# A change to a kernel

A Trainium2 kernel in raw Bass. Each change is traced through the code before it is run; then its result is given, and at the end why.

## The inputs

From the reference program:

~~~python
kernel_name = 'mk_prb_d2_jaxref_r8_28e499'
~~~

The reference program's inputs, by name, type and shape:

~~~text
L0_attn_x: float32 [32, 256, 128]
L0_attn_rms_w: float32 [128]
L0_attn_in_proj: float32 [128, 512]
L0_attn_conv_w: float32 [256, 4]
L0_attn_conv_b: float32 [256]
L0_attn_x_proj: float32 [256, 40]
L0_attn_dt_w: float32 [8, 256]
L0_attn_dt_b: float32 [256]
L0_attn_A_log: float32 [256, 16]
L0_attn_D: float32 [256]
L0_attn_out_proj: float32 [256, 128]
L0_ffn_Wr: float32 [128, 8]
L0_ffn_br: float32 [8]
L0_ffn_W1: float32 [8, 128, 512]
L0_ffn_b1: float32 [8, 512]
L0_ffn_W2: float32 [8, 512, 128]
L0_ffn_b2: float32 [8, 128]
L1_attn_Wq_down: float32 [128, 1024]
L1_attn_Wk_down: float32 [128, 1024]
L1_attn_Wv_down: float32 [128, 1024]
L1_attn_Wq_up_c: float32 [64, 4]
L1_attn_Wq_up_e: float32 [64, 4]
L1_attn_Wk_up_c: float32 [64, 4]
L1_attn_Wk_up_e: float32 [64, 4]
L1_attn_Wv_up: float32 [64, 8]
L1_attn_Wc: float32 [128, 128]
L1_ffn_wg: float32 [128, 128]
L1_ffn_we: float32 [128, 128, 128]
~~~

## The kernel

This version passes the check below. Parts that the changes do not touch are left out, as marked.

~~~python
from contextlib import ExitStack
import numpy as np
import concourse.bass as bass
from concourse import mybir
F32 = mybir.dt.float32
BF16 = mybir.dt.bfloat16
ALU = mybir.AluOpType
ACT = mybir.ActivationFunctionType
AX = mybir.AxisListType
P = 128
NTOK = 32 * 256
NT = NTOK // P
D = 128
L = 256
EPS = 1e-5
T0 = 512
J0 = T0 // P
IT0 = NTOK // T0
HALF = 2
S = 16
RANK = 8
E0 = 8
FB = 4
# ... lines 24 to 27 left out
        self.sem, self.per = sem, per
    def at(self, c, k):
        return c * self.per + (2 * self.per + k)
def layer0(nc, ctx, t, dram, b_d):
    def sb(name, shape, dt=F32):
        return ctx.enter_context(nc.sbuf_tensor(name, shape, dt))
    def signal(name, per):
# ... lines 35 to 42 stand in the diff
    A = sb("A", [P, HALF, S]); Dp = sb("Dp", [P, HALF]); outproj = sb("outproj", [P, HALF, D])
# ... lines 44 to 50 stand in the diff
    hi = sb("hi", [3 * S, T0], BF16); rest = sb("rest", [3 * S, T0]); mid = sb("mid", [3 * S, T0], BF16)
    dtB = sb("dtB", [P, T0])
# ... lines 53 to 61 left out
    hT = sb("hT", [P, 2, FB, T0])
    dA = ctx.enter_context(nc.psum_tensor("dA", [P, HALF, T0], F32))
    UP = [ctx.enter_context(nc.psum_tensor(f"UP{i}", [P, 512], F32)) for i in range(2)]
    DN = ctx.enter_context(nc.psum_tensor("DN", [P, 512], F32))
    Cp = [ctx.enter_context(nc.psum_tensor(f"Cp{i}", [P, 512], F32)) for i in range(2)]
    FRO = ctx.enter_context(nc.psum_tensor("FRO", [P, 512], F32))
# ... lines 68 to 72 left out
    hi_done = signal("hi_done", 1); mid_done = signal("mid_done", 1); sp_done = signal("sp_done", 3)
    relu_done = signal("relu_done", E0 * FB); da_ready = signal("da_ready", 2 * S)
    conv_step = signal("conv_step", 8); gate_step = signal("gate_step", 15); z_done = signal("z_done", 2)
    xi_done = signal("xi_done", 1); rest_done = signal("rest_done", 1); cc_done = signal("cc_done", 1)
# ... lines 77 to 87 stand in the diff
        (rmsw[:], dram["L0_attn_rms_w"].rearrange("(p a) -> p a", a=1)),
        (inproj[:], dram["L0_attn_in_proj"]),
        (ident[:], dram["c_ident"]), (identb[:], dram["c_identb"]), (sel[:].rearrange("p a b -> p (a b)"), dram["c_sel"]),
        (tri8[:], dram["c_tri8"]), (split[:], dram["c_split"]),
        (convw[:], dram["L0_attn_conv_w"].rearrange("(h p) k -> p h k", p=P)),
        (convb[:], dram["L0_attn_conv_b"].rearrange("(h p) -> p h", p=P)),
        (dtb[:], dram["L0_attn_dt_b"].rearrange("(h p) -> p h", p=P)),
        (dtw[DT_AT:DT_AT + RANK, :], dram["L0_attn_dt_w"]),
        (A[:], dram["L0_attn_A_log"].rearrange("(h p) s -> p h s", p=P)),
        (Dp[:], dram["L0_attn_D"].rearrange("(h p) -> p h", p=P)),
# ... lines 98 to 115 stand in the diff
            fore(s, 1, 1)
        with eng.Fori(0, IT0 // 2 - 1) as i:
            for k in range(2):
                it, par = i * 2 + (1 + k), 1 - k
                for s in range(S):
                    slot(s, it, par)
                    fore(s, it + 1, 1 - par)
        for s in range(S):
            slot(s, IT0 - 1, 1, final=True)
        end(IT0 - 1, 1)
# ... lines 126 to 138 stand in the diff
            src = b_d[par if k < S // 2 else 1 - par]
            if k == S // 2:
                sp.wait_ge(b_stored.sem, b_stored.at(it + 1, 16))
                sp.sem_inc(sp_paced, 1)
            sp.wait_ge(dbx_ready.sem, dbx_ready.at(it, 2 * k - 2))
            pair = 2 * k % S
            sp.dma_start(Bs[:, k % 2], src[pair:pair + 2, :].unsqueeze(0).to_broadcast([P, 2, T0])).then_inc(b_loaded[k % 2].sem, 16)
        def slot(s, it, par, first=False, final=False):
            if s % 2 == 1 and not (final and s + 3 >= S):
                load_b((s + 3) // 2, it, par)
        def fore(s, n, q):
            if s == 9:
                sp.wait_ge(dt_copied.sem, dt_copied.at(n, 1))
                sp.dma_start(b_d[q], dtB[B_AT:B_AT + S, :]).then_inc(b_stored.sem, 16)
        def start():
# ... lines 154 to 166 stand in the diff
                pe.wait_ge(xT_copied.sem, xT_copied.at(it + 1, 1))
            for f in blocks:
                k = e * FB + f
                pe.wait_ge(relu_done.sem, relu_done.at(it, k - 1))
                nc.tensor.matmul(UP[k % 2][:], W1[:, e % E0, f * P:(f + 1) * P], xnT[:, q, :], start=True, stop=True).then_inc(upf.sem, 1)
        def down(e, it, tiles):
            if tiles[0] == 0:
                pe.wait_ge(relu_done.sem, relu_done.at(it, (e + 1) * FB))
                pe.wait_ge(acc_done.sem, acc_done.at(it, e))
# ... lines 176 to 181 left out
        def output(it, par, last_one=False):
            if not last_one:
                pe.wait_ge(gT_copied.sem, gT_copied.at(it + 1, 1))
            pe.wait_ge(yz_done.sem, yz_done.at(it, 1))
            for j in range(J0):
                nc.tensor.matmul(FRO[:, j * P:(j + 1) * P], gT[:, par, :], b2[:, j, :], start=True, stop=False)
                for h in range(HALF):
                    last = nc.tensor.matmul(FRO[:, j * P:(j + 1) * P], y[:, par, h, j * P:(j + 1) * P], outproj[:, h, :],
                                            start=False, stop=(h == 1))
            last.then_inc(outf.sem, 1)
        def make_c(s, it, par):
            q = par if s < S else 1 - par
            if s == S:
                pe.wait_ge(cc_done.sem, cc_done.at(it + 1, 1))
# ... lines 196 to 201 stand in the diff
            more_up = not (final and s == S - 2)
            if s % 2 == 1:
                down(s // 2, it, range(0, 2))
            elif more_up:
# ... lines 206 to 214 left out
        def fore(s, n, q):
            if s == 1:
                pe.wait_ge(xn_ready.sem, xn_ready.at(n, 2))
                pe.wait_ge(gT_copied.sem, gT_copied.at(n - 1, 1))
                pe.wait_ge(x_done.sem, x_done.at(n - 2, 1))
# ... lines 220 to 256 left out
                nc.tensor.matmul(FRO[:], dtw[DT_AT:DT_AT + RANK, h * P:(h + 1) * P], dtB[DT_AT:DT_AT + RANK, :], start=True, stop=True).then_inc(front.sem, 1)
            elif s == 11:
# ... lines 259 to 276 stand in the diff
                act.wait_ge(delta_done.sem, delta_done.at(it + 1, 1))
            act.wait_ge(scan_done.sem, scan_done.at(it, s))
            for h in range(HALF):
                nc.scalar.activation(dA[:, h, :].rearrange("p (b l) -> p b l", l=L)[:, :, 1:L],
                                     delta[:, q, h, :].rearrange("p (b l) -> p b l", l=L)[:, :, 1:L],
                                     ACT.Exp, scale=A[:, h, s % S:s % S + 1]).then_inc(da_ready.sem, 1)
        def relus(e, it, blocks):
            for f in blocks:
                k = e * FB + f
                act.wait_ge(upf.sem, upf.at(it, k + 1))
                if f == 0:
                    act.wait_ge(downf.sem, downf.at(it, e - 1))
                nc.scalar.activation(hT[:, e % 2, f, :], UP[k % 2][:], ACT.Relu, bias=b1[:, e % E0, f:f + 1]).then_inc(relu_done.sem, 1)
        def start():
            relus(E0, -1, range(FB))
            make_da(S, -1, 1)
        def slot(s, it, par, first=False, final=False):
            ups = s % 2 == 0 and not (final and s == S - 2)
            if ups:
                relus(s // 2 + 1, it, range(0, 2))
# ... lines 297 to 300 left out
        def fore(s, n, q):
            if s == 2:
                act.wait_ge(upf.sem, upf.at(n - 2, E0 * FB))
                act.wait_ge(front.sem, front.at(n, 1))
                nc.scalar.copy(xnT[:, q, :], FRO[:]).then_inc(xT_copied.sem, 1)
            elif s == 3:
                act.wait_ge(front.sem, front.at(n, 2))
                nc.scalar.copy(xrT[:], FRO[:]).then_inc(xT_copied.sem, 1)
# ... lines 309 to 320 left out
            elif s == 9:
                act.wait_ge(front.sem, front.at(n, 8))
                act.wait_ge(b_stored.sem, b_stored.at(n - 1, 16))
                nc.scalar.copy(dtB[B_AT:DT_AT + RANK, :], FRO[B_AT:DT_AT + RANK, :]).then_inc(dt_copied.sem, 1)
                nc.scalar.copy(hi[:], FRO[0:3 * S, :]).then_inc(hi_done.sem, 1)
            elif s == 10:
                act.wait_ge(rest_done.sem, rest_done.at(n, 1))
                act.wait_ge(cc_done.sem, cc_done.at(n - 1, 1))
                nc.scalar.copy(mid[:], rest[:]).then_inc(mid_done.sem, 1)
            elif s == 12:
                act.wait_ge(outf.sem, outf.at(n - 2, 1))
                act.wait_ge(front.sem, front.at(n, 11))
                nc.scalar.copy(gT[:, q, :], FRO[0:J0 * E0, 0:P]).then_inc(gT_copied.sem, 1)
                act.wait_ge(u_done.sem, u_done.at(n, 2))
                nc.scalar.activation(soft[:], u[:], ACT.Abs).then_inc(sp_done.sem, 1)
                act.wait_ge(sp_done.sem, sp_done.at(n, 1))
                nc.scalar.activation(soft[:], soft[:], ACT.Exp, scale=-1.0).then_inc(sp_done.sem, 1)
# ... lines 338 to 349 stand in the diff
        def make_dbx(s, it, par):
# ... lines 351 to 355 left out
            pool.wait_ge(scan_done.sem, scan_done.at(it, s - 1))
            nc.gpsimd.tensor_tensor(dBx[:, s % 2], dx[:, q], Bs[:, k % 2, s % 2, :].unsqueeze(1).to_broadcast([P, HALF, T0]),
                                    ALU.mult).then_inc(dbx_ready.sem, 1)
        def slot(s, it, par, first=False, final=False):
            if not (final and s + 1 >= S):
                make_dbx(s + 1, it, par)
        def fore(s, n, q):
            def wide(v):
# ... lines 364 to 369 stand in the diff
                pool.wait_ge(xn_ready.sem, xn_ready.at(n, 1))
                nc.gpsimd.tensor_tensor(XN[:], XR[:], wide(rstd), ALU.mult).then_inc(xn_ready.sem, 1)
            elif s == 1:
                pool.wait_ge(xn_ready.sem, xn_ready.at(n, 2))
                nc.gpsimd.tensor_tensor(XR[:], XN[:], wide(rrms), ALU.mult).then_inc(xn_ready.sem, 1)
            elif s == 2:
                pool.wait_ge(x_done.sem, x_done.at(n - 2, 1))
                pool.sem_inc(paced, 1)
# ... lines 378 to 386 left out
        pipeline(fore, lambda: make_dbx(S, -1, 1), slot, lambda it, par: None, pool)
# ... lines 388 to 405 stand in the diff
        nc.vector.tensor_scalar(convb[:], convb[:], 0.5, None, ALU.mult)
# ... lines 407 to 410 left out
        def add(s, it, par):
            if s == 0:
                dve.wait_ge(y_init.sem, y_init.at(it, 1))
            dve.wait_ge(prod_done.sem, prod_done.at(it, s + 1))
            dve.wait_ge(add_done.sem, add_done.at(it, s))
            nc.vector.tensor_tensor(y[:, par], y[:, par], H[:, s % 2], ALU.add).then_inc(add_done.sem, 1)
        def close(it, par):
            add(S - 1, it, par)
            dve.wait_ge(add_done.sem, add_done.at(it, S))
            nc.vector.tensor_tensor(y[:, par], y[:, par], zs[:, par], ALU.mult).then_inc(yz_done.sem, 1)
        def store(it, par):
            dve.wait_ge(outf.sem, outf.at(it, 1))
# ... lines 423 to 428 stand in the diff
            if e == 0:
                dve.wait_ge(xn_ready.sem, xn_ready.at(it, 4))
            for j in range(J0):
                last = nc.vector.scalar_tensor_tensor(FF[:, par, j, :], DN[:, j * P:(j + 1) * P], gate[:, par, j, e:e + 1],
                                                      FF[:, par, j, :], ALU.mult, ALU.add)
            last.then_inc(acc_done.sem, 1)
        def slot(s, it, par, first=False, final=False):
            dve.wait_ge(da_ready.sem, da_ready.at(it, 2 * s + 2))
            dve.wait_ge(dbx_ready.sem, dbx_ready.at(it, s + 1))
            dve.wait_ge(add_done.sem, add_done.at(it, s - 1))
            nc.vector.tensor_tensor_scan(H[:, s % 2].rearrange("p h t -> p (h t)"), dA[:].rearrange("p h t -> p (h t)"),
                                         dBx[:, s % 2].rearrange("p h t -> p (h t)"), 0.0, ALU.mult, ALU.add).then_inc(scan_done.sem, 1)
# ... lines 441 to 449 left out
            dve.wait_ge(scan_done.sem, scan_done.at(it, s + 1))
            dve.wait_ge(cready.sem, cready.at(it, s + 1))
            nc.vector.tensor_tensor(H[:, s % 2], H[:, s % 2], Cp[s % 2][:].unsqueeze(1).to_broadcast([P, HALF, T0]), ALU.mult).then_inc(prod_done.sem, 1)
        def end(it, par):
# ... lines 454 to 463 left out
        def fore(s, n, q):
# ... lines 465 to 469 left out
            if s == 4 or s == 6:
                b = (s - 4) // 2
                dve.wait_ge(front.sem, front.at(n, 3 + 2 * b))
                src, dst = seqs(FRO[:]), seqs(xch[:, b, :])
# ... lines 474 to 488 left out
            elif s == 8:
# ... lines 490 to 493 left out
                nc.vector.tensor_tensor(lg[:], lg[:], over(g4[:, 0, :]), ALU.subtract).then_inc(gate_step.sem, 1)
            elif s == 9:
# ... lines 496 to 503 left out
                tri = tri8[:].rearrange("p (e o) -> p e o", o=E0).unsqueeze(1).to_broadcast([P, J0, E0, E0])
# ... lines 505 to 519 left out
            elif s == 12:
# ... lines 521 to 523 left out
                nc.vector.scalar_tensor_tensor(soft[:], one_w[:], -1.0, soft[:], ALU.add, ALU.subtract).then_inc(log_step.sem, 1)
                dve.wait_ge(log_step.sem, log_step.at(n, 2))
                nc.vector.scalar_tensor_tensor(u[:], u[:], 0.0, soft[:], ALU.max, ALU.subtract).then_inc(log_step.sem, 1)
            elif s == 13:
                dve.wait_ge(sp_done.sem, sp_done.at(n, 3))
                nc.vector.scalar_tensor_tensor(lnw[:], one_w[:], 1.0, lnw[:], ALU.is_gt, ALU.mult).then_inc(log_step.sem, 1)
# ... lines 530 to 537 stand in the diff
GROUPS = 4
HG = HEADS // GROUPS
TERMS = ((0, 0), (0, 1), (0, 2), (1, 0), (1, 1), (2, 0))
KQ = len(TERMS) * DH
# ... lines 542 to 577 stand in the diff
    def signal(name, per):
        return Signal(ctx.enter_context(nc.semaphore(name)), per)
    def sem(name):
# ... lines 581 to 590 stand in the diff
    XN = sb("XN2", [P, 2, J1, D]); XM = sb("XM2", [P, J1, D]); xnT = sb("xnT2", [P, L])
    t1 = sb("t1", [P, 2, L]); t2 = sb("t2", [P, 2, L]); QK = sb("QK", [P, 2, L]); R1 = sb("R1", [P, 2, L])
    SPL = sb("SPL", [P, 3, 2, L], BF16)
# ... lines 594 to 596 left out
    PT = sb("PT", [P, 2, 1536])
# ... lines 598 to 603 left out
    SS = [ctx.enter_context(nc.psum_tensor(f"SS{i}", [P, 1536], F32)) for i in range(2)]
# ... lines 605 to 613 left out
    top = signal("top", 4); rope = signal("rope", 2); route = signal("route", 13); max_done = signal("max_done", 8)
    nm_step = signal("nm_step", 4); epi = signal("epi", 4); x_upd = signal("x_upd", 1)
    xn_ready = signal("xn_ready1", 2); rest = signal("rest1", 3); v_placed = signal("v_placed", 1)
# ... lines 617 to 641 stand in the diff
        def do(piece, *args):
            if piece is not None:
                piece(*args)
        def step(c, par, normed=True, fronted=True, passed1=True, passed2=True, closed=True):
# ... lines 646 to 695 left out
        step(NSEQ - 1, 1, normed=False, fronted=False, passed1=False)
# ... lines 697 to 703 stand in the diff
        sp.wait_ge(stat_step, 1)
        sp.sem_inc(xn_stored.sem, 32)
        sp.sem_inc(parts_out.sem, 32)
        for half in range(2):
            sp.sem_inc(parts_in[half].sem, 2 * 16 * 12)
        sp.sem_inc(nm_out.sem, 32)
        sp.sem_inc(nm_in.sem, 32)
        def norm(c, par):
            sp.wait_ge(xn_ready.sem, xn_ready.at(c, 2))
            sp.dma_start(xn_d.rearrange("(i p) d -> p i d", p=P)[:, bass.ds(c * J1, J1), :], XN[:, par]).then_inc(xn_stored.sem, 16)
            sp.dma_start(WE[:, bass.ds(c * (E1 // NSEQ), E1 // NSEQ), :],
                         dram["L1_ffn_we"].rearrange("e d f -> d e f")[:, bass.ds(c * (E1 // NSEQ), E1 // NSEQ), :]).then_inc(we_loaded, 16)
            sp.dma_start(y_d.rearrange("(p c r) d -> p c (r d)", p=P, c=NSEQ)[:, bass.ds(c, 1), :],
                         zeros[:].unsqueeze(1)).then_inc(yzero, 16)
        def load(half, c, par):
            sp.wait_ge(p2.sem, p2.at(c - 2, 2 * half + 2))
            heads = slice(half * HEADS // 2, (half + 1) * HEADS // 2)
            src = parts_d[par].rearrange("(h d) (r q t) -> d r q h t", d=DH, r=3, q=2)
            for n, term in enumerate(TERMS):
                for q, dst in enumerate((QS, KS)):
                    sp.dma_start(dst[par][DH * n:DH * n + DH, heads, :], src[:, term[q], q, heads, :]).then_inc(parts_in[half].sem, 16)
# ... lines 725 to 743 left out
        schedule(sp, norm=norm, front=front, split=split, pass1=pass1, maxima=maxima)
# ... lines 745 to 747 left out
        sp.wait_ge(yzero, 16 * NSEQ)
    @block.tensor
    def _(pe):
# ... lines 751 to 768 stand in the diff
            if k == 0:
# ... lines 770 to 827 left out
        def values(g, c, par):
# ... lines 829 to 834 left out
            for j in range(HG):
                h, rows = HG * g + j, slice(32 * j, 32 * j + DH + 1)
# ... lines 837 to 884 left out
    @block.scalar
# ... lines 886 to 901 stand in the diff
        def front(k, c, par):
            if k == 0:
                act.wait_ge(fr_x.sem, fr_x.at(c, 1))
                act.wait_ge(fr_rot.sem, fr_rot.at(c - 1, 1))
                nc.scalar.copy(xnT[:], FR[:, 0:L]).then_inc(xT_done.sem, 1)
            elif k == 1:
# ... lines 908 to 910 left out
                nc.scalar.copy(VN[:, par], vg[:, :, 0, :, :]).then_inc(v_done.sem, 1)
        def split(k, c, par):
# ... lines 913 to 915 left out
            nc.scalar.copy(SPL[:, k], (QK if k == 0 else R1)[:]).then_inc(part_done.sem, 1)
        def maxima(c, par):
            act.wait_ge(fr_nm.sem, fr_nm.at(c, 1))
            act.wait_ge(nm_out.sem, nm_out.at(c - 1, 16))
            nc.scalar.copy(NMT[:], FRb[0:3 * HEADS, 0:L]).then_inc(nm_copied.sem, 1)
        def pass2(g, c, par):
            act.wait_ge(p2.sem, p2.at(c, g + 1))
            act.wait_ge(pv.sem, pv.at(c, g - 1))
            nc.scalar.activation(PT[:, g % 2, :], SS[0][:], ACT.Exp, scale=SCALE).then_inc(exp_done.sem, 1)
        def values(g, c, par):
            if g % 2 == 1:
# ... lines 927 to 929 left out
                nc.scalar.copy(OSB[:, 2 * k:2 * k + 2, :], OT[:]).then_inc(ot_copied.sem, 1)
        def epilogue(k, c, par):
            if k == 2:
                act.wait_ge(fr_y.sem, fr_y.at(c, 1))
                act.wait_ge(fr_wc.sem, fr_wc.at(c - 1, 1))
                nc.scalar.copy(yT[:], FR[:, 0:L]).then_inc(yT_done.sem, 1)
        schedule(act, front=front, split=split, maxima=maxima, pass2=pass2, values=values, epilogue=epilogue)
    @block.gpsimd
    def _(pool):
# ... lines 939 to 945 stand in the diff
        for i in range(2):
            nc.gpsimd.memset(V[i][:], 1.0).then_inc(poolset, 1)
        pool.wait_ge(stat_step, 12)
        def norm(c, par):
# ... lines 950 to 953 left out
            nc.gpsimd.tensor_tensor(XM[:], X[:, bass.ds(c * J1, J1), :], wide(mean), ALU.subtract).then_inc(xn_ready.sem, 1)
            pool.wait_ge(xn_ready.sem, xn_ready.at(c, 1))
            nc.gpsimd.tensor_tensor(XN[:, par], XM[:], wide(rstd), ALU.mult).then_inc(xn_ready.sem, 1)
        def split(k, c, par):
            if k == 0:
# ... lines 959 to 961 left out
                nc.gpsimd.tensor_tensor(R1[:], QK[:], SPL[:, 0], ALU.subtract).then_inc(rest.sem, 1)
            else:
                pool.wait_ge(part_done.sem, part_done.at(c, 2))
                nc.gpsimd.tensor_tensor(SPL[:, 2], R1[:], SPL[:, 1], ALU.subtract).then_inc(rest.sem, 1)
        def pass2(g, c, par):
            if g == 0:
                pool.wait_ge(v_done.sem, v_done.at(c, 1))
                pool.wait_ge(pv.sem, pv.at(c - 2, GROUPS))
                pool.sem_inc(pool_paced, 1)
                nc.gpsimd.tensor_copy(V[par][:, :, :, 0:DH], VN[:, par]).then_inc(v_placed.sem, 1)
        schedule(pool, norm=norm, split=split, pass2=pass2)
    @block.vector
    def _(dve):
        for s in (top, rope, route, max_done, nm_step, epi, x_upd):
            dve.sem_inc(s.sem, 2 * s.per)
        nc.vector.memset(OT[:], 0.0)
# ... lines 978 to 984 stand in the diff
            dve.wait_ge(route.sem, route.at(c, k))
        def front(k, c, par):
            fr = FR[:].rearrange("p (q t) -> p q t", q=2)
            tiles = bass.ds(c * J1, J1)
            wide = lambda v: v[:].unsqueeze(1).to_broadcast([P, 2, L])
            if k == 1:
# ... lines 991 to 993 left out
                dve.sem_inc(paced, 1)
# ... lines 995 to 997 left out
                dve.sem_inc(paced, 1)
                for j in range(J1):
                    nc.vector.max_index(ix[:, j, :], mx[:, j, :], FR[:, (2 * j + 1) * P:(2 * j + 2) * P]).then_inc(top.sem, 1)
            elif k == 2:
                dve.wait_ge(fr_qk.sem, fr_qk.at(c, 1))
                dve.wait_ge(rest.sem, rest.at(c - 1, 1))
                nc.vector.tensor_tensor(t1[:], fr, wide(cos), ALU.mult).then_inc(rope.sem, 1)
            elif k == 3:
                dve.wait_ge(fr_rot.sem, fr_rot.at(c, 1))
                nc.vector.tensor_tensor(t2[:], fr, wide(sin), ALU.mult).then_inc(rope.sem, 1)
# ... lines 1008 to 1013 left out
            elif k >= 4:
# ... lines 1015 to 1022 left out
                if j == J1 - 1:
                    nc.vector.tensor_copy(LG[:, tiles, :], mx[:, :, 0:2])
                    nc.vector.tensor_copy(LOC[:, tiles, :], loc[:]).then_inc(route.sem, 1)
        def pass1(g, c, par):
# ... lines 1027 to 1029 left out
            nc.vector.tensor_reduce(NM[:, 0, HG * g:HG * g + HG], SS[1][:, 0:512].rearrange("p (h k) -> p h k", h=HG),
                                    AX.X, ALU.max, negate=True).then_inc(max_done.sem, 1)
# ... lines 1032 to 1060 left out
def experts1(nc, ctx, t, dram, scratch, out):
    def sb(name, shape, dt=F32):
        return ctx.enter_context(nc.sbuf_tensor(name, shape, dt))
    def sem(name):
        return ctx.enter_context(nc.semaphore(name))
    X, ident, WE, carry, iota = t["X"], t["ident"], t["WE"], t["carry"], t["iota"]
# ... lines 1067 to 1235 left out
def constants():
# ... lines 1237 to 1254 left out
    cos, sin = np.ones((HEADS, DH, L), np.float32), np.zeros((HEADS, DH, L), np.float32)
# ... lines 1256 to 1259 left out
    c["c_maskq"], c["c_maskk"] = np.tile(q, (1, HG)).astype(bf16), np.tile(q.T, (1, HG)).astype(bf16)
    c["c_tri"] = np.triu(np.ones((P, P), np.float32)).astype(bf16)
    c["c_iota"] = np.tile(np.arange(P, dtype=np.float32), (P, 1))
# ... lines 1263 to 1267 left out
def build(nc, dram, out):
    def scr(name, shape, dt):
        return nc.dram_tensor(name, shape, dt, kind="Internal").ap()
    scratch = {
# ... lines 1272 to 1274 left out
        "nm": [scr(f"s_nm{i}", [3 * HEADS, L], BF16) for i in range(2)],
    }
    with ExitStack() as ctx:
# ... lines 1278 to 1284 stand in the diff
                 LG=sb("LG", [P, NT, 2]), LOC=sb("LOC", [P, NT, 2]), iota=sb("iota", [P, P]))
        with ExitStack() as c1:
            layer1(nc, c1, t, dram, scratch)
# ... lines 1288 to 1293 left out
def kernel(**inputs):
# ... lines 1295 to 1299 left out
    arrays, dram = {}, {}
    for name, a in given.items():
        arrays[f"in_{name}"] = a
        dram[name] = nc.dram_tensor(f"in_{name}", a.shape, mybir.dt.from_np(a.dtype), kind="ExternalInput").ap()
# ... lines 1304 to 1307 left out
~~~

## The check

Each version is built for the chip and then run in the instruction-level simulator with its race detector on. The run must end, and the outputs must be finite and agree with the reference within bounds. A version can fail by a data race, a semaphore race, a deadlock, NaN or inf, wrong values, a read of memory that it has not written, or a refusal by the build. The simulator fills memory that was never written with NaN and refuses most reads of bytes that still belong to an earlier tile. The race detector takes semaphore waits and drains, with what follows from them, as order. Queue order serves between TensorE's matmuls and transposes, except in the row-tile case below; on another engine it does not order a compute instruction's write after an earlier compute instruction's read, whatever the distance. It also counts as data races, when nothing orders them, two engines on one PSUM bank and 32-partition quadrant, reads included; two matmuls from different row tiles of one tiling mode into one bank and quadrant; and two Pool instructions in which different Q7 cores both read or both write the same 16 partitions, the cores being counted from each operand's start partition. A wait on an engine's compute instruction covers its earlier compute instructions. Most reads of SBUF or PSUM bytes last written under another tensor's name are refused, padding included.

## Change 1, to the kernel above

~~~diff
--- before.py
+++ after.py
@@ -35,8 +35,9 @@
         return Signal(ctx.enter_context(nc.semaphore(name)), per)
     def sem(name):
         return ctx.enter_context(nc.semaphore(name))
-    X = t["X"]
-    ident, identb = t["ident"], t["identb"]
+    XC, XT = 6, (NT - J0) // 6
+    X, stats = t["X"], t["stats"]
+    ident, identb, wvg = t["ident"], t["identb"], t["wvg"]
     inproj = sb("inproj", [P, 4 * P]); rmsw = sb("rmsw", [P, 1])
     convw = sb("convw", [P, HALF, 4]); convb = sb("convb", [P, HALF])
     xproj = sb("xproj", [P, HALF, 104]); dtw = sb("dtw", [P, HALF * P]); dtb = sb("dtb", [P, HALF])
@@ -44,7 +45,7 @@
     Wr = sb("Wr", [P, E0]); br = sb("br", [P, E0]); W1 = sb("W1", [P, E0, FB * P]); b1 = sb("b1", [P, E0, FB])
     W2 = sb("W2", [P, E0, FB, D]); b2 = sb("b2", [J0 * E0, J0, D])
     sel = sb("sel", [3 * S, S, P], BF16); tri8 = sb("tri8", [P, E0 * E0]); split = sb("split", [P, 2])
-    stats = sb("stats", [P, NT, 6]); mean = sb("mean", [P, NT]); rstd = sb("rstd", [P, NT]); rrms = sb("rrms", [P, NT])
+    mean = sb("mean", [P, NT]); rstd = sb("rstd", [P, NT]); rrms = sb("rrms", [P, NT])
     q1 = sb("q1", [P, NT]); q2 = sb("q2", [P, NT])
     XN = sb("XN", [P, J0, D]); XR = sb("XR", [P, J0, D]); xrT = sb("xrT", [P, T0])
     xch = sb("xch", [P, HALF, T0]); xi = sb("xi", [P, HALF, T0]); th = sb("th", [P, HALF, T0]); tz = sb("tz", [P, HALF, T0])
@@ -77,11 +78,12 @@
     u_done = signal("u_done", 2); log_step = signal("log_step", 4); delta_done = signal("delta_done", 1)
     scan_done = signal("scan_done", S); prod_done = signal("prod_done", S)
     add_done = signal("add_done", S); acc_done = signal("acc_done", E0); yz_done = signal("yz_done", 1)
-    x_done = signal("x_done", 1)
+    x_done = signal("x_done", 1); restat = signal("restat", 1)
     xn_ready = signal("xn_ready", 4); dbx_ready = signal("dbx_ready", S); y_init = signal("y_init", 1)
     dx_done = signal("dx_done", 1)
     b_stored = signal("b_stored", 16); b_loaded = [signal(f"b_loaded{i}", 16 * S // 4) for i in range(2)]
-    loaded = sem("loaded"); xloaded = sem("xloaded"); zeroed = sem("zeroed"); stat_step = sem("stat_step")
+    wloaded = sem("wloaded"); dloaded = sem("dloaded"); wT = sem("wT"); wTc = sem("wTc"); wE = sem("wE"); stat_step2 = sem("stat_step2")
+    root_done2 = sem("root_done2"); loaded = sem("loaded"); xloaded = [sem(f"xloaded{i}") for i in range(XC + 1)]; zeroed = sem("zeroed"); stat_step = sem("stat_step")
     root_done = sem("root_done"); prep = sem("prep"); aexp = sem("aexp"); paced = sem("paced0"); sp_paced = sem("sp_paced")
     block = ctx.enter_context(nc.Block())
     loads = [
@@ -98,18 +100,37 @@
         (outproj[:], dram["L0_attn_out_proj"].rearrange("(h p) n -> p h n", p=P)),
         (Wr[:], dram["L0_ffn_Wr"]),
         (br[:], dram["L0_ffn_br"].rearrange("(a e) -> a e", a=1).to_broadcast([P, E0])),
-        (W1[:], dram["L0_ffn_W1"].rearrange("e p f -> p e f")),
-        (b1[:], dram["L0_ffn_b1"].rearrange("e (b p) -> p e b", p=P)),
-        (W2[:].rearrange("p e b n -> p (e b) n"), dram["L0_ffn_W2"].rearrange("e (b p) n -> p (e b) n", p=P)),
     ]
     xp = dram["L0_attn_x_proj"].rearrange("(h p) n -> p h n", p=P)
     for r in range(3):
         loads.append((xproj[:, :, S * r:S * r + S], xp[:, :, RANK + S:RANK + 2 * S]))
     loads.append((xproj[:, :, B_AT:B_AT + S], xp[:, :, RANK:RANK + S]))
     loads.append((xproj[:, :, DT_AT:DT_AT + RANK], xp[:, :, 0:RANK]))
-    def pipeline(fore, start, slot, end, eng):
+    wloads = [
+        (b1[:], dram["L0_ffn_b1"].rearrange("e (b p) -> p e b", p=P)),
+        (W1[:], dram["L0_ffn_W1"].rearrange("e p f -> p e f")),
+        (W2[:].rearrange("p e b n -> p (e b) n"), dram["L0_ffn_W2"].rearrange("e (b p) n -> p (e b) n", p=P)),
+    ]
+    flat = hT[:].rearrange("p a b c -> p (a b c)")
+    WD, WDT = flat[:, 0:3 * HEADS * LAT].rearrange("p (n c) -> p n c", n=3), flat[:, 3 * HEADS * LAT:4 * HEADS * LAT]
+    BD = H[:].rearrange("p a b c -> p (a b c)")[:, 0:3 * 4 * DH].rearrange("p (n r h d) -> p n r h d", n=3, r=2, h=2)
+    dloads = [(WD[:, n, :], dram[f"L1_attn_W{k}_down"]) for n, k in enumerate("qkv")]
+    for hh in range(2):
+        rows = slice(LAT * hh, LAT * hh + LAT)
+        for n, k in enumerate("qk"):
+            c_, e_ = dram[f"L1_attn_W{k}_up_c"], dram[f"L1_attn_W{k}_up_e"]
+            dloads += [(BD[rows, n, 0, hh, 0:4], c_), (BD[rows, n, 0, hh, 4:8], e_)]
+            pair = e_.rearrange("l (i two) -> l i two", two=2)
+            dst = BD[rows, n, 1, hh, 4:8].rearrange("p (i two) -> p i two", two=2)
+            dloads += [(dst[:, :, 0:1], pair[:, :, 1:2]), (dst[:, :, 1:2], pair[:, :, 0:1])]
+        dloads += [(BD[rows, 2, 0, hh, :], dram["L1_attn_Wv_up"])]
+    FIRST, OTHERS = slice(0, J0), slice(J0, NT)
+    STATS_END = 2 * XC
+    PROJ0 = 8
+    def pipeline(fore, start, slot, end, eng, between=lambda s: None):
         for s in range(S):
             fore(s, 0, 0)
+            between(s)
         start()
         for s in range(S):
             slot(s, 0, 0, first=True)
@@ -126,13 +147,19 @@
     @block.sync
     def _(sp):
         xd = dram["L0_attn_x"].rearrange("b (j p) d -> p (b j) d", p=P)
-        for g in range(8):
-            sp.dma_start(X[:, 8 * g:8 * g + 8, :], xd[:, 8 * g:8 * g + 8, :]).then_inc(xloaded, 16)
+        sp.dma_start(X[:, 0:J0, :], xd[:, 0:J0, :]).then_inc(xloaded[0], 16)
         sp.wait_ge(zeroed, 1)
         for dst, src in loads:
             sp.dma_start(dst, src, allow_slow_non_contiguous=True).then_inc(loaded, 16)
+        for g in range(XC):
+            tiles = slice(J0 + g * XT, J0 + (g + 1) * XT)
+            sp.dma_start(X[:, tiles, :], xd[:, tiles, :]).then_inc(xloaded[g + 1], 16)
+        for dst, src in wloads:
+            sp.dma_start(dst, src, allow_slow_non_contiguous=True).then_inc(wloaded, 16)
+        for dst, src in dloads:
+            sp.dma_start(dst, src, allow_slow_non_contiguous=True).then_inc(dloaded, 16)
         for j in range(J0):
-            sp.dma_start(b2[E0 * j:E0 * j + E0, j, :], dram["L0_ffn_b2"]).then_inc(loaded, 16)
+            sp.dma_start(b2[E0 * j:E0 * j + E0, j, :], dram["L0_ffn_b2"]).then_inc(wloaded, 16)
         for s in (b_stored, *b_loaded):
             sp.sem_inc(s.sem, 2 * s.per)
         def load_b(k, it, par):
@@ -154,13 +181,27 @@
             load_b(S // 2, -1, 1)
             load_b(S // 2 + 1, -1, 1)
         pipeline(fore, start, slot, lambda it, par: None, sp)
-    LOADED = 16 * (len(loads) + J0)
+    LOADED = 16 * len(loads)
     @block.tensor
     def _(pe):
         for s in (front, upf, downf, cready, outf):
             pe.sem_inc(s.sem, 2 * s.per)
         pe.wait_ge(loaded, LOADED)
         pe.wait_ge(prep, 1)
+        def project(n, part):
+            if part == 0:
+                pe.wait_ge(dloaded, 16 * len(dloads))
+                if n:
+                    pe.wait_ge(wTc, 2 * n)
+                for b in range(8):
+                    last = nc.tensor.transpose(dA[:].rearrange("p h t -> p (h t)")[:, b * P:(b + 1) * P], WD[:, n, b * P:(b + 1) * P], ident[:])
+                last.then_inc(wT, 1)
+            else:
+                pe.wait_ge(wTc, 2 * n + 1)
+                for b in range(8):
+                    last = nc.tensor.matmul(Cp[0][:, b * 32:b * 32 + 32], WDT[:, b * P:(b + 1) * P],
+                                            BD[:, n, :, :, :].rearrange("p r h d -> p (r h d)"), start=True, stop=True)
+                last.then_inc(wE, 1)
         def up(e, it, par, blocks):
             q = par if e < E0 else 1 - par
             if e == E0 and blocks[0] == 0:
@@ -196,6 +237,7 @@
             pe.wait_ge(prod_done.sem, prod_done.at(it, s - 1))
             nc.tensor.matmul(Cp[s % 2][:], sel[:, s % S, :], CC[:, q, :], start=True, stop=True).then_inc(cready.sem, 1)
         def start():
+            pe.wait_ge(wloaded, 16 * (len(wloads) + J0))
             up(E0, -1, 1, range(FB))
             make_c(S, -1, 1)
         def slot(s, it, par, first=False, final=False):
@@ -259,18 +301,40 @@
                 pe.wait_ge(gate_step.sem, gate_step.at(n, 15))
                 pe.wait_ge(u_done.sem, u_done.at(n, 2))
                 nc.tensor.transpose(FRO[0:J0 * E0, 0:P], gate[:, q].rearrange("p j e -> p (j e)"), ident[:]).then_inc(front.sem, 1)
-        pipeline(fore, start, slot, lambda it, par: output(it, par, last_one=True), pe)
+        def between(s):
+            if PROJ0 <= s < PROJ0 + 6:
+                project((s - PROJ0) // 2, (s - PROJ0) % 2)
+        pipeline(fore, start, slot, lambda it, par: output(it, par, last_one=True), pe, between)
     @block.scalar
     def _(act):
         for s in (xT_copied, tanh_z, tanh_x, gexp, gT_copied, dt_copied, hi_done, mid_done, sp_done, relu_done, da_ready):
             act.sem_inc(s.sem, 2 * s.per)
         act.wait_ge(loaded, LOADED)
         nc.scalar.activation(A[:], A[:], ACT.Exp).then_inc(aexp, 1)
-        act.wait_ge(stat_step, 7)
-        nc.scalar.activation(stats[:, :, 0], q1[:], ACT.Sqrt).then_inc(root_done, 1)
-        act.wait_ge(stat_step, 15)
-        nc.scalar.activation(stats[:, :, 0], q2[:], ACT.Sqrt).then_inc(root_done, 1)
+        def roots(tiles, stat_step, root_done):
+            act.wait_ge(stat_step, 7)
+            nc.scalar.activation(stats[:, tiles, 0], q1[:, tiles], ACT.Sqrt).then_inc(root_done, 1)
+            act.wait_ge(stat_step, 15)
+            nc.scalar.activation(stats[:, tiles, 0], q2[:, tiles], ACT.Sqrt).then_inc(root_done, 1)
+        roots(FIRST, stat_step, root_done)
         act.wait_ge(prep, 1)
+        def project(n, part):
+            if part == 0:
+                act.wait_ge(wT, n + 1)
+                nc.scalar.copy(WDT, dA[:].rearrange("p h t -> p (h t)")).then_inc(wTc, 1)
+                return
+            act.wait_ge(wE, n + 1)
+            e = Cp[0][:, 0:256].rearrange("p (b r d) -> p b r d", r=2, d=2 * DH)
+            if n == 2:
+                nc.scalar.copy(wvg[:, 0:P].rearrange("p (b d) -> p b d", b=8), e[:, :, 0, :]).then_inc(wTc, 1)
+            else:
+                nc.scalar.copy(t["wq" if n == 0 else "wk"][:].rearrange("p (b d) -> p b d", b=8), e[:, :, 0, :])
+                nc.scalar.copy(t["wqr" if n == 0 else "wkr"][:].rearrange("p (b d) -> p b d", b=8), e[:, :, 1, :]).then_inc(wTc, 1)
+        def between(s):
+            if PROJ0 <= s < PROJ0 + 6:
+                project((s - PROJ0) // 2, (s - PROJ0) % 2)
+            if s == STATS_END:
+                roots(OTHERS, stat_step2, root_done2)
         def make_da(s, it, par):
             q = par if s < S else 1 - par
             if s == S:
@@ -338,12 +402,13 @@
             elif s == 13:
                 act.wait_ge(log_step.sem, log_step.at(n, 2))
                 nc.scalar.activation(lnw[:], one_w[:], ACT.Ln).then_inc(sp_done.sem, 1)
-        pipeline(fore, start, slot, lambda it, par: None, act)
+        pipeline(fore, start, slot, lambda it, par: None, act, between)
     @block.gpsimd
     def _(pool):
         for s in (xn_ready, dbx_ready, y_init, dx_done):
             pool.sem_inc(s.sem, 2 * s.per)
         nc.gpsimd.memset(xproj[:], 0.0)
+        nc.gpsimd.memset(H[:, 0, 0, 0:3 * 4 * DH], 0.0)
         nc.gpsimd.memset(b2[:], 0.0).then_inc(zeroed, 1)
         pool.wait_ge(stat_step, 20)
         pool.wait_ge(prep, 1)
@@ -364,6 +429,8 @@
                 return v[:, bass.ds(n * J0, J0)].unsqueeze(2).to_broadcast([P, J0, D])
             xs = X[:, bass.ds(n * J0, J0), :]
             if s == 0:
+                if isinstance(n, int) and n == 1:
+                    pool.wait_ge(stat_step2, 20)
                 pool.wait_ge(front.sem, front.at(n - 1, 2))
                 pool.sem_inc(paced, 1)
                 nc.gpsimd.tensor_tensor(XR[:], xs, wide(mean), ALU.subtract).then_inc(xn_ready.sem, 1)
@@ -388,18 +455,36 @@
     @block.vector
     def _(dve):
         for s in (conv_step, gate_step, z_done, xi_done, rest_done, cc_done, u_done, log_step, delta_done,
-                  scan_done, prod_done, add_done, acc_done, yz_done, x_done):
+                  scan_done, prod_done, add_done, acc_done, yz_done, x_done, restat):
             dve.sem_inc(s.sem, 2 * s.per)
-        nc.vector.memset(dA[:].rearrange("p h (b l) -> p h b l", l=L)[:, :, :, 0:1], 0.0)
-        dve.wait_ge(xloaded, 16 * 8)
-        token_stats(nc, dve, X, stats, mean, rstd, q1, q2, stat_step, root_done)
-        dve.wait_ge(stat_step, 12)
-        nc.vector.tensor_tensor(q2[:], q2[:], rstd[:], ALU.mult).then_inc(stat_step, 1)
-        dve.wait_ge(stat_step, 13)
-        nc.vector.tensor_tensor(q2[:], q2[:], rstd[:], ALU.mult).then_inc(stat_step, 1)
-        dve.wait_ge(stat_step, 14)
-        nc.vector.tensor_scalar(q2[:], q2[:], EPS, None, ALU.add).then_inc(stat_step, 1)
-        inverse_root(nc, dve, rrms, q2, stats, stat_step, root_done, 15, 2)
+        def norms(tiles, stat_step, root_done):
+            token_stats(nc, dve, tiles, stats, mean, rstd, q1, q2, stat_step, root_done)
+            r, b = rstd[:, tiles], q2[:, tiles]
+            dve.wait_ge(stat_step, 12)
+            nc.vector.tensor_tensor(b, b, r, ALU.mult).then_inc(stat_step, 1)
+            dve.wait_ge(stat_step, 13)
+            nc.vector.tensor_tensor(b, b, r, ALU.mult).then_inc(stat_step, 1)
+            dve.wait_ge(stat_step, 14)
+            nc.vector.tensor_scalar(b, b, EPS, None, ALU.add).then_inc(stat_step, 1)
+            inverse_root(nc, dve, rrms[:, tiles], b, stats[:, tiles, 0], stat_step, root_done, 15, 2)
+        dve.wait_ge(xloaded[0], 16)
+        for i in range(J0):
+            last = nc.vector.bn_stats(stats[:, i, :], X[:, i, :])
+        last.then_inc(stat_step, 1)
+        norms(FIRST, stat_step, root_done)
+        def between(s):
+            if s < STATS_END:
+                if s % 2 == 0:
+                    dve.wait_ge(xloaded[1 + s // 2], 16)
+                for i in range(J0 + s * XT // 2, J0 + (s + 1) * XT // 2):
+                    last = nc.vector.bn_stats(stats[:, i, :], X[:, i, :])
+                if s == STATS_END - 1:
+                    last.then_inc(stat_step2, 1)
+            elif s == STATS_END:
+                norms(OTHERS, stat_step2, root_done2)
+            elif s == S - 1:
+                dve.wait_ge(wTc, 6)
+                nc.vector.memset(dA[:].rearrange("p h (b l) -> p h b l", l=L)[:, :, :, 0:1], 0.0)
         dve.wait_ge(loaded, LOADED)
         nc.vector.tensor_scalar(inproj[:], inproj[:], rmsw[:], None, ALU.mult)
         nc.vector.tensor_scalar(convw[:], convw[:], 0.5, None, ALU.mult)
@@ -423,6 +508,11 @@
             dve.wait_ge(acc_done.sem, acc_done.at(it, E0))
             nc.vector.tensor_tensor(X[:, bass.ds(it * J0, J0), :], FRO[:].rearrange("p (j d) -> p j d", d=D), FF[:, par],
                                     ALU.add).then_inc(x_done.sem, 1)
+            dve.wait_ge(x_done.sem, x_done.at(it, 1))
+            for j in range(J0):
+                last = nc.vector.bn_stats(stats[:, bass.ds(it * J0 + j, 1), :].rearrange("p o s -> p (o s)"),
+                                          X[:, bass.ds(it * J0 + j, 1), :].rearrange("p o d -> p (o d)"))
+            last.then_inc(restat.sem, 1)
         def accumulate(e, it, par):
             dve.wait_ge(downf.sem, downf.at(it, e + 1))
             dve.wait_ge(acc_done.sem, acc_done.at(it, e))
@@ -530,8 +620,8 @@
                 dve.wait_ge(log_step.sem, log_step.at(n, 4))
                 dve.wait_ge(da_ready.sem, da_ready.at(n - 2, 2 * S))
                 nc.vector.tensor_tensor(delta[:, q], u[:], lnw[:], ALU.add).then_inc(delta_done.sem, 1)
-        pipeline(fore, lambda: None, slot, end, dve)
-        dve.wait_ge(x_done.sem, x_done.at(IT0 - 1, 1))
+        pipeline(fore, lambda: None, slot, end, dve, between)
+        dve.wait_ge(restat.sem, restat.at(IT0 - 1, 1))
 J1 = L // P
 NSEQ = NTOK // L
 HEADS, LAT, DH = 16, 64, 8
@@ -542,36 +632,34 @@
 SCALE = 1.0 / float(np.sqrt(DH))
 E1, CAP = 128, 32
 NSLOT = E1 * CAP
-def token_stats(nc, dve, X, stats, mean, rstd, q1, q2, stat_step, root_done):
-    for i in range(NT):
-        last = nc.vector.bn_stats(stats[:, i, :], X[:, i, :])
-    last.then_inc(stat_step, 1)
+def token_stats(nc, dve, tiles, stats, mean, rstd, q1, q2, stat_step, root_done):
     dve.wait_ge(stat_step, 1)
-    me, mo = stats[:, :, 1], stats[:, :, 4]
-    nc.vector.tensor_tensor(q1[:], me, mo, ALU.subtract).then_inc(stat_step, 1)
-    nc.vector.tensor_tensor(mean[:], me, mo, ALU.add)
-    nc.vector.tensor_tensor(rstd[:], stats[:, :, 2], stats[:, :, 5], ALU.add).then_inc(stat_step, 1)
+    me, mo = stats[:, tiles, 1], stats[:, tiles, 4]
+    m, r, a, b = mean[:, tiles], rstd[:, tiles], q1[:, tiles], q2[:, tiles]
+    nc.vector.tensor_tensor(a, me, mo, ALU.subtract).then_inc(stat_step, 1)
+    nc.vector.tensor_tensor(m, me, mo, ALU.add)
+    nc.vector.tensor_tensor(r, stats[:, tiles, 2], stats[:, tiles, 5], ALU.add).then_inc(stat_step, 1)
     dve.wait_ge(stat_step, 3)
-    nc.vector.tensor_tensor(q2[:], q1[:], q1[:], ALU.mult)
-    nc.vector.tensor_scalar(mean[:], mean[:], 0.5, None, ALU.mult).then_inc(stat_step, 1)
+    nc.vector.tensor_tensor(b, a, a, ALU.mult)
+    nc.vector.tensor_scalar(m, m, 0.5, None, ALU.mult).then_inc(stat_step, 1)
     dve.wait_ge(stat_step, 4)
-    nc.vector.tensor_scalar(q2[:], q2[:], 0.25, None, ALU.mult).then_inc(stat_step, 1)
+    nc.vector.tensor_scalar(b, b, 0.25, None, ALU.mult).then_inc(stat_step, 1)
     dve.wait_ge(stat_step, 5)
-    nc.vector.scalar_tensor_tensor(q2[:], rstd[:], 1.0 / D, q2[:], ALU.mult, ALU.add).then_inc(stat_step, 1)
+    nc.vector.scalar_tensor_tensor(b, r, 1.0 / D, b, ALU.mult, ALU.add).then_inc(stat_step, 1)
     dve.wait_ge(stat_step, 6)
-    nc.vector.tensor_scalar(q1[:], q2[:], EPS, None, ALU.add).then_inc(stat_step, 1)
-    inverse_root(nc, dve, rstd, q1, stats, stat_step, root_done, 7, 1)
+    nc.vector.tensor_scalar(a, b, EPS, None, ALU.add).then_inc(stat_step, 1)
+    inverse_root(nc, dve, r, a, stats[:, tiles, 0], stat_step, root_done, 7, 1)
 def inverse_root(nc, dve, out, v, root, stat_step, root_done, k, r):
     dve.wait_ge(root_done, r)
-    nc.vector.reciprocal(out[:], root[:, :, 0]).then_inc(stat_step, 1)
+    nc.vector.reciprocal(out, root).then_inc(stat_step, 1)
     dve.wait_ge(stat_step, k + 1)
-    nc.vector.tensor_tensor(root[:, :, 0], out[:], out[:], ALU.mult).then_inc(stat_step, 1)
+    nc.vector.tensor_tensor(root, out, out, ALU.mult).then_inc(stat_step, 1)
     dve.wait_ge(stat_step, k + 2)
-    nc.vector.tensor_tensor(root[:, :, 0], root[:, :, 0], v[:], ALU.mult).then_inc(stat_step, 1)
+    nc.vector.tensor_tensor(root, root, v, ALU.mult).then_inc(stat_step, 1)
     dve.wait_ge(stat_step, k + 3)
-    nc.vector.tensor_scalar(root[:, :, 0], root[:, :, 0], -0.5, 1.5, ALU.mult, ALU.add).then_inc(stat_step, 1)
+    nc.vector.tensor_scalar(root, root, -0.5, 1.5, ALU.mult, ALU.add).then_inc(stat_step, 1)
     dve.wait_ge(stat_step, k + 4)
-    nc.vector.tensor_tensor(out[:], out[:], root[:, :, 0], ALU.mult).then_inc(stat_step, 1)
+    nc.vector.tensor_tensor(out, out, root, ALU.mult).then_inc(stat_step, 1)
 def layer1(nc, ctx, t, dram, scratch):
     def sb(name, shape, dt=F32):
         return ctx.enter_context(nc.sbuf_tensor(name, shape, dt))
@@ -581,10 +669,10 @@
         return ctx.enter_context(nc.semaphore(name))
     X, ident, identb, WE, carry = t["X"], t["ident"], t["identb"], t["WE"], t["carry"]
     EF, EU, LG, LOC, iota = t["EF"], t["EU"], t["LG"], t["LOC"], t["iota"]
-    stats = sb("stats1", [P, NT, 6]); mean = sb("mean1", [P, NT]); rstd = sb("rstd1", [P, NT])
+    stats, wq, wk, wqr, wkr, wvg = (t[n] for n in ("stats", "wq", "wk", "wqr", "wkr", "wvg"))
+    mean = sb("mean1", [P, NT]); rstd = sb("rstd1", [P, NT])
     q1 = sb("q11", [P, NT]); q2 = sb("q21", [P, NT])
-    wq = sb("wq", [P, P]); wk = sb("wk", [P, P]); wqr = sb("wqr", [P, P]); wkr = sb("wkr", [P, P])
-    wvg = sb("wvg", [P, 2 * P]); wc = sb("wc", [P, D])
+    wc = sb("wc", [P, D])
     cos = sb("cos", [P, L]); sin = sb("sin", [P, L])
     maskq = sb("maskq", [P, HG, P], BF16); maskk = sb("maskk", [P, HG, P], BF16)
     tri = sb("tri", [P, P], BF16); ones = sb("ones", [P, P], BF16)
@@ -617,25 +705,12 @@
     xn_stored = signal("xn_stored", 16); parts_out = signal("parts_out", 16); parts_in = [signal(f"parts_in{i}", 16 * 12) for i in range(2)]
     nm_out = signal("nm_out", 16); nm_in = signal("nm_in", 16)
     loaded = sem("loaded1"); stat_step = sem("stat_step1"); root_done = sem("root_done1"); we_loaded = sem("we_loaded")
-    wT = sem("wT"); wTc = sem("wTc"); wE = sem("wE"); cleared = sem("cleared"); yzero = sem("yzero")
+    yzero = sem("yzero")
     poolset = sem("poolset"); paced = sem("paced"); pool_paced = sem("pool_paced")
-    down = {n: dram[f"L1_attn_W{n}_down"] for n in "qkv"}
-    WD = sb("WD", [P, 3, HEADS * LAT]); BD = sb("BD", [P, 3, 2, 2, DH])
-    WDT = PT[:, 0, 0:8 * P]
     block = ctx.enter_context(nc.Block())
-    loads = [(WD[:, n, :], down[k]) for n, k in enumerate("qkv")]
-    for hh in range(2):
-        rows = slice(LAT * hh, LAT * hh + LAT)
-        for n, k in enumerate("qk"):
-            c_, e_ = dram[f"L1_attn_W{k}_up_c"], dram[f"L1_attn_W{k}_up_e"]
-            loads += [(BD[rows, n, 0, hh, 0:4], c_), (BD[rows, n, 0, hh, 4:8], e_)]
-            pair = e_.rearrange("l (i two) -> l i two", two=2)
-            dst = BD[rows, n, 1, hh, 4:8].rearrange("p (i two) -> p i two", two=2)
-            loads += [(dst[:, :, 0:1], pair[:, :, 1:2]), (dst[:, :, 1:2], pair[:, :, 0:1])]
-        loads += [(BD[rows, 2, 0, hh, :], dram["L1_attn_Wv_up"])]
-    loads += [(wvg[:, P:], dram["L1_ffn_wg"]), (wc[:], dram["L1_attn_Wc"]), (cos[:], dram["c_cos"]), (sin[:], dram["c_sin"]),
-              (maskq[:].rearrange("p a b -> p (a b)"), dram["c_maskq"]), (maskk[:].rearrange("p a b -> p (a b)"), dram["c_maskk"]),
-              (tri[:], dram["c_tri"]), (iota[:], dram["c_iota"])]
+    loads = [(wvg[:, P:], dram["L1_ffn_wg"]), (wc[:], dram["L1_attn_Wc"]), (cos[:], dram["c_cos"]), (sin[:], dram["c_sin"]),
+             (maskq[:].rearrange("p a b -> p (a b)"), dram["c_maskq"]), (maskk[:].rearrange("p a b -> p (a b)"), dram["c_maskk"]),
+             (tri[:], dram["c_tri"]), (iota[:], dram["c_iota"])]
     LOADED = 16 * len(loads)
     parts_d, nm_d, xn_d, y_d = scratch["parts"], scratch["nm"], scratch["xn"], scratch["y"]
     def schedule(eng, norm=None, front=None, split=None, pass1=None, maxima=None, pass2=None, values=None, epilogue=None):
@@ -697,7 +772,6 @@
         step(NSEQ, 0, normed=False, fronted=False, passed1=False, passed2=False)
     @block.sync
     def _(sp):
-        sp.wait_ge(cleared, 1)
         for dst, src in loads:
             sp.dma_start(dst, src, allow_slow_non_contiguous=True).then_inc(loaded, 16)
         sp.wait_ge(poolset, 2)
@@ -751,18 +825,6 @@
         for s in (fr_x, fr_vg, fr_qk, fr_rot, fr_route, fr_nm, fr_o, fr_y, fr_wc, p1, p2, pv):
             pe.sem_inc(s.sem, 2 * s.per)
         pe.wait_ge(loaded, LOADED)
-        for n in range(3):
-            if n:
-                pe.wait_ge(wTc, 2 * n)
-            for b in range(8):
-                last = nc.tensor.transpose(SS[0][:, b * P:(b + 1) * P], WD[:, n, b * P:(b + 1) * P], ident[:])
-            last.then_inc(wT, 1)
-            pe.wait_ge(wTc, 2 * n + 1)
-            for b in range(8):
-                last = nc.tensor.matmul(SS[1][:, b * 32:b * 32 + 32], WDT[:, b * P:(b + 1) * P],
-                                        BD[:, n, :, :, :].rearrange("p r h d -> p (r h d)"), start=True, stop=True)
-            last.then_inc(wE, 1)
-        pe.wait_ge(wTc, 6)
         pe.wait_ge(poolset, 2)
         pe.wait_ge(stat_step, 1)
         def front(k, c, par):
@@ -886,16 +948,6 @@
     def _(act):
         for s in (xT_done, v_done, part_done, nm_copied, exp_done, ot_copied, yT_done):
             act.sem_inc(s.sem, 2 * s.per)
-        for n in range(3):
-            act.wait_ge(wT, n + 1)
-            nc.scalar.copy(WDT, SS[0][:, 0:1024]).then_inc(wTc, 1)
-            act.wait_ge(wE, n + 1)
-            e = SS[1][:, 0:256].rearrange("p (b r d) -> p b r d", r=2, d=2 * DH)
-            if n == 2:
-                nc.scalar.copy(wvg[:, 0:P].rearrange("p (b d) -> p b d", b=8), e[:, :, 0, :]).then_inc(wTc, 1)
-            else:
-                nc.scalar.copy((wq, wk)[n][:].rearrange("p (b d) -> p b d", b=8), e[:, :, 0, :])
-                nc.scalar.copy((wqr, wkr)[n][:].rearrange("p (b d) -> p b d", b=8), e[:, :, 1, :]).then_inc(wTc, 1)
         act.wait_ge(poolset, 2)
         act.wait_ge(stat_step, 7)
         nc.scalar.activation(stats[:, :, 0], q1[:], ACT.Sqrt).then_inc(root_done, 1)
@@ -939,7 +991,6 @@
         pool.sem_inc(xn_ready.sem, 2 * xn_ready.per)
         pool.sem_inc(rest.sem, 2 * rest.per)
         pool.sem_inc(v_placed.sem, 2)
-        nc.gpsimd.memset(BD[:], 0.0).then_inc(cleared, 1)
         nc.gpsimd.memset(zeros[:], 0.0)
         nc.gpsimd.memset(ones[:], 1.0)
         nc.gpsimd.memset(carry[:], 0.0)
@@ -978,7 +1029,8 @@
         nc.vector.memset(NMS[:], 0.0)
         for i in range(2):
             nc.vector.memset(KS[i][32:64], 1.0)
-        token_stats(nc, dve, X, stats, mean, rstd, q1, q2, stat_step, root_done)
+        dve.sem_inc(stat_step, 1)
+        token_stats(nc, dve, slice(0, NT), stats, mean, rstd, q1, q2, stat_step, root_done)
         dve.wait_ge(poolset, 2)
         def step(ins, c, k):
             ins.then_inc(route.sem, 1)
@@ -1278,7 +1330,10 @@
         def sb(name, shape, dt=F32):
             return ctx.enter_context(nc.sbuf_tensor(name, shape, dt))
         U32 = mybir.dt.uint32
-        t = {"X": sb("X", [P, NT, D]), "ident": sb("ident", [P, P]), "identb": sb("identb", [P, P], BF16)}
+        t = {"X": sb("X", [P, NT, D]), "ident": sb("ident", [P, P]), "identb": sb("identb", [P, P], BF16),
+             "stats": sb("stats", [P, NT, 6]), "wvg": sb("wvg", [P, 2 * P])}
+        for name in ("wq", "wk", "wqr", "wkr"):
+            t[name] = sb(name, [P, P])
         with ExitStack() as c0:
             layer0(nc, c0, t, dram, scratch["b"])
         t.update(WE=sb("WE", [P, E1, D]), carry=sb("carry", [P, 2, P]), EF=sb("EF", [P, NT, 2]), EU=sb("EU", [P, NT, 2], U32),
~~~

### Trace

1. Hunks in order.
- Layer 0 names: `XC, XT = 6, 10`; `stats` and `wvg` come from `t`; `mean`, `rstd`, `rrms` stay.
- Semaphores: `restat`, `wloaded`, `dloaded`, `wT`, `wTc`, `wE`, `stat_step2`, `root_done2`, seven `xloaded`.
- Loads split into `loads`, `wloads`, `dloads`; `WD`, `WDT` alias `hT`; `BD` aliases `H`; `pipeline` gains `between`.
- SP: reordered loads. PE and ACT: `project` through PSUM `dA` and `Cp[0]`. ACT: `roots` in two parts.
- Pool: memset of `H[:, 0, 0, 0:96]`; wait on `stat_step2`.
- DVE: statistics in two parts; the `dA` memset moves into `between(15)`; `store` adds `bn_stats`; the final wait becomes `restat`.
- `token_stats`, `inverse_root` take slices. Layer 1 loses `WD`, `BD`, `cleared`, the projection, and starts `stat_step` with `dve.sem_inc`. `build` allocates the shared tensors.

2. Loads. Chunk g covers tiles 4+10g to 13+10g, the last ending at 64. In `between(s)` DVE takes tiles 4+5s to 8+5s: s=0 gives 4 to 8, s=5 gives 29 to 33 (chunk 2), s=11 gives 59 to 63. The wait `xloaded[1 + s // 2]` matches each. Every transfer in flight on one semaphore is waited for as a full total (`16 * len(dloads)`, `16 * (len(wloads) + J0)`), so no partial count is trusted.
`b1` has no direct wait on ACT, but `relus` waits on `upf`, and PE's `start` waits on `wloaded` first. Closed.

3. The aliases. `hT` holds 2*4*512 = 4096 floats per partition; `WD` takes 0 to 3071 and `WDT` 3072 to 4095. `BD` is 3*2*2*8 = 96 floats of `H`, exactly the slice cleared by Pool. The clear precedes the `b2` memset, whose `zeroed` SP awaits, so the DMA follows the zeros. First later write of `hT`: ACT's `relus(E0, -1, ...)`, after `upf`, which PE raises after its projection. First visible later write of `H`: the scan in `slot(0)`, after DVE's `wTc` ≥ 6. Reads stay under the allocated names.

4. Projection counts. For n=0, PE transposes into `dA` (two banks) and raises `wT` to 1; ACT copies, `wTc`=1; PE waits `2*0+1`, multiplies into `Cp[0]`, `wE`=1; ACT copies twice, `wTc`=2. For n=1 PE waits 2, then 3. For n=2 it waits 4, then 5; ACT ends with `wTc`=6 in `between(13)`. PE is the only matmul writer and each evacuation is awaited. All eight products use `start=True` on their own columns with one matmul each, so cleared bits harm no accumulation.

5. Can the interleaving deadlock? ACT `between(12)` runs `roots(OTHERS)`, waiting on `stat_step2` ≥ 7 from DVE `between(12)`. DVE first finishes `fore(12)`, needing `sp_done` from ACT's `fore(12)`, which precedes ACT's `between(12)`. ACT's `fore(13)` needs `log_step` 2 from DVE's `fore(12)`. DVE's `fore(13)` needs `sp_done` 3 from ACT's `fore(13)`. Each step points backwards; no cycle.

6. Statistics steps: value 1 from `bn_stats`, 2 to 7 from `token_stats`, 8 to 12 from `inverse_root`, 13 to 15 in `norms`, 16 to 20 from the second root. ACT waits 7 and 15, Pool 20: they agree. Pool's `n == 1` wait occurs in the unrolled `fore(s, 1, 1)`, before any later tile is needed.

7. The moved memset. Before, `nc.vector.memset(dA[...][:, :, :, 0:1], 0.0)` was DVE's first work. Now it sits in `between`:
`elif s == S - 1: dve.wait_ge(wTc, 6)` followed by the memset. The wait orders it after PE's transposes and ACT's `WDT` copies. Who else touches `dA` next? ACT in `start`: `make_da(S, -1, 1)` writes `dA[:, h, ...1:L]` for both h, thus both banks, all four quadrants. What does ACT wait for?
- `delta_done.at(0, 1)` = 0+2+1 = 3. `delta_done` is raised by the `delta` tensor_tensor, which directly continues the `s == 13` branch (the `lnw` line precedes its `log_step` 4 wait). That is before `between(15)`.
- `scan_done.at(-1, 16)` = -16+32+16 = 32, the preset value.
- before it, four `relus` waiting on `upf` and preset `downf`.

8. Could `upf` carry the memset? PE's `start` does `pe.wait_ge(wloaded, ...)`, then `up(E0, -1, 1, range(FB))`, waiting on `xT_copied` (ACT, slots 2 and 3) and `relu_done`. PE's printed `fore` waits on DVE end with `gate_step` 15 and `u_done` 2 at s=11. None is raised by or after the memset. ACT's printed `fore` chain ends at s=13 with `log_step` 2. DVE's next increment after the memset is in `slot(0)`, which itself waits on `da_ready` from that very `make_da`.
So DVE's memset has only predecessors (`wTc` 6, `delta`) and no increment that ACT observes before its Exp. ACT's Exp and the memset are unordered.

9. Does disjointness save it? The memset writes columns 0 and 256 of each bank, the Exp columns 1 to 255 and 257 to 511. The Trainium skill's PSUM page says collisions count by bank and quadrant, disjoint columns included, and that ScalarE against VectorE accesses collide. The check names two engines on one bank and quadrant a data race. The timing (four relus first) may keep them apart in practice, but no semaphore does.

10. Remaining places. `store`: `bn_stats` reads `X` after `x_done.at(it, 1)`; its `stats` tiles were last used in `norms`, whose ACT roots DVE awaited through `root_done` and `root_done2`. `restat` at the end covers all tiles for layer 1.
Layer 1's `dve.sem_inc(stat_step, 1)` fires on the sequencer and does not cover the memsets of `KS` and `OT`. Do users depend on it? Pool waits `stat_step` 12, raised by completed DVE work after those memsets, and PE and SP work on data descending from Pool's `norm`; closed for the printed path. `wvg` halves are written in different columns. Space grows by about 3 KiB in layer 0; the total cannot be formed because lines are left out.

11. Weighing. The unordered pair of step 7 exists on every schedule, since no wait joins the memset to the first Exp. It is met in layer 0, before anything of layer 1. The forecast is a data race on the PSUM banks of `dA`, DVE memset against ACT activation.

Verdict before the run: it fails with a data race (chance of passing: 6 in 100).

### Result

The version failed with a data race.

~~~text
PsumBankConflict: PSUM bank conflict (core 0): Activation WRITE(dA) and the earlier DVE WRITE(dA) both use PSUM bank 0, partitions 0-31, and nothing orders them: the earlier instruction is DVE instruction #148 and engine Activation is only synchronized with DVE instructions through #147.
Prior Instruction I-3451 : DVE Memset wait:S[wTc]>=6 out=[dt.float32@dA_set:[[1024, 128], [256, 4]]] mode=Const constant=0 
Current Instruction I-1872 : ACT Activation wait:S[scan_done]>=32 out=[dt.float32@dA_set+1:[[1024, 128], [256, 2], [1, 255]]] in=[dt.float32@delta_set+1:[[2048, 128], [256, 2], [1, 255]], 0, dt.float32@A_set:[[32, 128], [1, 1]], 0] func=ActivationFunctionType.Exp  update:S[da_ready]++1
~~~

## Trying a fix

Steps 7 to 9 already found this fault. Prior I-3451 is the DVE memset (#148) behind `wTc` ≥ 6; current I-1872 is ACT's first Exp behind `scan_done` ≥ 32, a preset. ACT knows DVE only through #147. The memset needs an increment that ACT awaits.

~~~diff
--- before.py
+++ after.py
@@ -354,4 +354,5 @@
         def start():
             relus(E0, -1, range(FB))
+            act.wait_ge(wTc, 7)
             make_da(S, -1, 1)
         def slot(s, it, par, first=False, final=False):
@@ -485,5 +486,5 @@
             elif s == S - 1:
                 dve.wait_ge(wTc, 6)
-                nc.vector.memset(dA[:].rearrange("p h (b l) -> p h b l", l=L)[:, :, :, 0:1], 0.0)
+                nc.vector.memset(dA[:].rearrange("p h (b l) -> p h b l", l=L)[:, :, :, 0:1], 0.0).then_inc(wTc, 1)
         dve.wait_ge(loaded, LOADED)
         nc.vector.tensor_scalar(inproj[:], inproj[:], rmsw[:], None, ALU.mult)
~~~

ACT raises `wTc` to 6 in `between(13)`; the memset alone makes it 7, after DVE's wait for 6, so no wait of PE (at most 5) can miscount. ACT's first Exp then follows the memset, and `da_ready` carries that order to the scan. DVE reaches `between(15)` without anything from ACT's `start`, so no cycle is seen. No space is added. The remaining risk is a second fault in layer 1 or in left-out lines. Chance of passing: 85 in 100.

The patched version passed the check.

The run confirms the order in the simulator; the patched version was not run on a chip. The patch cures the fault: the memset's own completion raises `wTc` to 7, and ACT's first Exp waits for it. ACT's four `relus` stay ahead of that wait, and no part of the change is given up. That DVE needs nothing from ACT's `start` leaned on left-out lines. Zeros written by ACT before `make_da` might serve too; that was not tried.

## Why change 1 failed

The deciding rule, from the message and the Trainium skill's PSUM page, counts bank and 32-partition quadrant, not address, so disjoint columns need an order too.

In the kernel before the change the memset was DVE's first compute instruction. ACT's early `stat_step` wait for 7, met by later DVE instructions, covered it.

On a chip (not run), the page says overlapping accesses raise `PSUM_COLLISION` and colliding writes are mostly dropped.

The trace in hindsight. Steps 7 to 9 decided it.

Step 4's "each evacuation is awaited" holds for PE, but its `wTc` counts do not show it for the last one. PE waits for `wTc` at 5 at most. The last copy out of `Cp[0]`, which raises `wTc` to 6, reaches PE through `relu_done`, first at `relu_done.at(-1, 33)` = 65 against a preset of 64, in `up` before `make_c`.

Step 5 rested on left-out lines for DVE's `sp_done` wait at s=12, and step 8 on PE's partly hidden `fore`. The patched version's pass settles the deadlock doubt of step 5 and the `sem_inc(stat_step, 1)` doubt of step 10 for the simulator.

To carry over. When a PSUM initialisation moves later on its engine, list the completion increments of the initialisation itself and of the later instructions on its engine. Check that another engine's first access to the same bank and quadrant after the new place is ordered after one of them, directly or through other engines, even where the columns are disjoint.
